# A change to a kernel

A Trainium2 kernel in Tile. Each change is traced through the code before it is run; then its result is given, and at the end why.

## The inputs

From the reference program:

~~~python
kernel_name = 'mk_conv_preact_d4_conv_nchw32_f53d75'
~~~

The reference program's inputs, by name, type and shape:

~~~text
x: float32 [8, 32, 256, 256]
L0_conv_w1: float32 [32, 32, 3, 3]
L0_conv_b1: float32 [32]
L0_conv_g1: float32 [32]
L0_conv_beta1: float32 [32]
L0_conv_w2: float32 [32, 32, 3, 3]
L0_conv_b2: float32 [32]
L0_conv_g2: float32 [32]
L0_conv_beta2: float32 [32]
L1_conv_t_grid: float32 [1, 256]
L1_conv_x_grid: float32 [1, 256]
L1_conv_wp1r: float32 [32, 32, 4]
L1_conv_wp1i: float32 [32, 32, 4]
L1_conv_wp2r: float32 [32, 32, 4]
L1_conv_wp2i: float32 [32, 32, 4]
L1_conv_wrr: float32 [32, 32, 4, 4]
L1_conv_wri: float32 [32, 32, 4, 4]
L2_conv_pn_g: float32 [32]
L2_conv_pn_b: float32 [32]
L2_conv_k1_ln_g: float32 [16]
L2_conv_k1_ln_b: float32 [16]
L2_conv_k1_ws: float32 [16, 128]
L2_conv_k1_wb: float32 [16, 16]
L2_conv_k1_bb: float32 [16]
L2_conv_k2_ln_g: float32 [16]
L2_conv_k2_ln_b: float32 [16]
L2_conv_k2_ws: float32 [16, 128]
L2_conv_k2_wb: float32 [16, 16]
L2_conv_k2_bb: float32 [16]
L2_conv_k3_ln_g: float32 [32]
L2_conv_k3_ln_b: float32 [32]
L2_conv_k3_ws: float32 [32, 256]
L2_conv_k3_wb: float32 [32, 32]
L2_conv_k3_bb: float32 [32]
L2_conv_k4_ln_g: float32 [32]
L2_conv_k4_ln_b: float32 [32]
L2_conv_k4_ws: float32 [32, 256]
L2_conv_k4_wb: float32 [32, 32]
L2_conv_k4_bb: float32 [32]
~~~

## The kernel

This version passes the check below. Parts that the changes do not touch are left out, as marked.

~~~python
import heapq
import math
from contextlib import ExitStack
import numpy as np
import concourse.bass as bass
import concourse.tile as tile
from concourse import mybir
from concourse._compat import with_exitstack
F32 = mybir.dt.float32
AF = mybir.ActivationFunctionType
ALU = mybir.AluOpType
AX = mybir.AxisListType
PSUM = bass.MemoryType.PSUM
DRAM = bass.MemoryType.DRAM
P = 128
NB = 8
NC = 32
# ... lines 18 to 20 left out
FD = 512
UN = 4 * FD
# ... lines 23 to 27 left out
NGRID = 8
# ... lines 29 to 35 left out
LOG_SET = "natural_log_exp_and_others"
# ... lines 37 to 42 left out
        self.stat = stat
        self.kept = {}
    def keep(self, name, pool=None):
        if name not in self.kept:
            src = self.ins[name]
            t = (pool or self.const).tile(list(src.shape), F32, name=f"k_{name}", tag=f"k_{name}", bufs=1)
            self.nc.sync.dma_start(t[:], src)
            if pool is not None:
                return t
            self.kept[name] = t
        return self.kept[name]
    def fill(self, name, value):
        if name not in self.kept:
            t = self.const.tile([P, 1], F32, name=f"f_{name}", tag=f"f_{name}")
            self.nc.gpsimd.memset(t[:], value)
            self.kept[name] = t
        return self.kept[name]
class Buf:
    def __init__(self, pool, shape, tag, bufs, late=0.0):
        self.pool, self.shape, self.tag, self.bufs, self.late = pool, shape, tag, bufs, late
        self.log = []
        self.users = 0
        self.held = False
        self.tile = None
    def __getitem__(self, key):
        return self.get()[key]
    def get(self):
        if self.tile is None:
            self.tile = self.pool.tile(self.shape, F32, name=self.tag, tag=self.tag, bufs=self.bufs)
        return self.tile
class Task:
    def __init__(self, rank, engine, took, fn, bufs, lag):
        self.rank, self.engine, self.took, self.fn, self.bufs, self.lag = rank, engine, took, fn, bufs, lag
        self.after = []
# ... lines 77 to 82 left out
        self.job = 0
    def add(self, engine, took, fn, reads=(), writes=(), sums=(), lag=None, lead=0.0):
        both = [(x, "r") for x in reads] + [(x, "w") for x in writes] + [(x, "s") for x in sums]
        both = [((x, None) if isinstance(x, Buf) else x, kind) for x, kind in both]
        bufs = list({id(x[0]): x[0] for x, _ in both}.values())
        task = Task((self.job - lead, len(self.tasks)), engine, took, fn, bufs, self.LAG if lag is None else lag)
        before = {}
        for (buf, part), kind in both:
            for other, p, k in buf.log:
                if (part is None or p is None or p == part) and (kind != k or kind == "w"):
                    before[id(other)] = other
            buf.log.append((task, part, kind))
        for other in before.values():
            if other is not task:
                other.after.append(task)
                task.left += 1
        for buf in bufs:
            if not buf.users and buf.tag is not None:
                turn = (self.job + buf.late, len(self.tasks))
                self.turns.setdefault(buf.tag, []).append((turn, id(buf)))
            buf.users += 1
        self.tasks.append(task)
# ... lines 105 to 110 left out
        count = 0
# ... lines 112 to 168 left out
        self.buf = buf
    def tile(self, shape, dtype, name, tag):
        return self.buf.get()
# ... lines 172 to 175 left out
    half = cx.stat.tile([P, n], F32, name="half", tag=f"half_{tag}", bufs=1)
# ... lines 177 to 179 left out
def combine_stats(cx, psum, mv, avg, eps, scale, bias, minus_mean=None):
# ... lines 181 to 194 left out
def flat(ap):
    return ap.rearrange("p a b -> p (a b)")
class Strip:
    def __init__(self, cx, plan, work, psum, wconv, bias, out, bn):
        self.cx, self.plan, self.work, self.psum = cx, plan, work, psum
        self.wconv, self.bias, self.out, self.bn = wconv, bias, out, bn
        self.gather, self.spread, self.halo = (cx.keep(n) for n in ("gather", "spread", "halo"))
# ... lines 202 to 206 left out
    def narrow(self, tag, bufs=1):
        return Buf(self.work, [P, FD], tag, bufs)
    @staticmethod
    def inner(pad, k, rows=UR, at=0):
        lo = 1 + UR * k + at
        return pad[:, lo : lo + rows, 1 : W + 1]
    def clear(self, pad):
        nc = self.cx.nc
        def go():
            nc.gpsimd.memset(pad[:, :, 0:1], 0.0)
            nc.gpsimd.memset(pad[:, :, W + 1 : W + 2], 0.0)
            nc.gpsimd.memset(pad[0:32, 0:1, :], 0.0)
            nc.gpsimd.memset(pad[96:128, RB + 1 : RB + 2, :], 0.0)
        self.plan.add("POOL", 2.0, go, [], [(pad, "border")])
    def norms(self, pn, sq, k):
        nc = self.cx.nc
        def go():
            for j in range(4):
                nc.tensor.matmul(
                    pn[32 * j : 32 * j + 32, :],
                    self.gather[:, k, :],
                    sq[:, j * FD : (j + 1) * FD],
                    start=k == 0,
                    stop=k == NU - 1,
                )
# ... lines 232 to 244 left out
        nc, plan = self.cx.nc, self.plan
# ... lines 246 to 270 left out
    def convolution(self, pad, b, k, w):
        nc, plan = self.cx.nc, self.plan
        acc = [Buf(self.psum, [P, 2, FD], "acc", 2) for _ in range(2)]
# ... lines 274 to 291 left out
            plan.add("PE", 3.6, lambda t=t: taps(range(3 * t, 3 * t + 3)), near + [w] * isinstance(w, Buf), acc)
# ... lines 293 to 312 left out
        for h in range(2):
# ... lines 314 to 319 left out
            plan.add(
                "DVE", 1.28,
                lambda pf=pf, h=h: nc.vector.tensor_tensor(
# ... lines 323 to 339 left out
    def cut(self, s, pn, lead=0.0):
        nc, plan = self.cx.nc, self.plan
# ... lines 342 to 349 left out
        nc, plan = self.cx.nc, self.plan
        w, p, z, f = (self.narrow(x) for x in ("w", "p", "z", "f"))
        act = lambda o, i, *a, **k: plan.add("ACT", 0.65, lambda: nc.scalar.activation(o[:], i[:], *a, **k), [i], [o])
        ts = lambda o, i, *a: plan.add("DVE", 0.4, lambda: nc.vector.tensor_scalar(o[:], i[:], *a), [i], [o])
        tt = lambda o, x, y, op: plan.add("DVE", 0.6, lambda: nc.vector.tensor_tensor(o[:], x[:], y[:], op), [x, y], [o])
        stt = lambda o, x, c, y, *ops: plan.add(
            "DVE", 0.6, lambda: nc.vector.scalar_tensor_tensor(o[:], x[:], c, y[:], *ops), [x, y], [o]
# ... lines 357 to 359 left out
        act(f, w, AF.Exp, scale=-0.5)
        act(w, w, AF.Exp, scale=0.5)
        ts(w, w, CLIP, None, ALU.min)
        act(p, w, AF.Ln, bias=1.0)
        act(z, w, AF.Ln, bias=1.0, scale=-1.0)
# ... lines 365 to 380 left out
    plan = strip.plan
# ... lines 382 to 384 left out
        for job in evenly(convs, prep):
# ... lines 386 to 390 left out
def first_pass(cx, x, v1):
# ... lines 392 to 395 left out
    with (
        cx.tc.tile_pool(name="padA", bufs=2) as padp,
        cx.tc.tile_pool(name="workA", bufs=2) as work,
        cx.tc.tile_pool(name="psA", bufs=2, space=PSUM) as psum,
    ):
        plan = Plan()
# ... lines 402 to 457 left out
def batch_norm(cx, bn, gamma, beta, tag):
    nc = cx.nc
    mv = cx.stat.tile([P, 2], F32, name="bmv", tag=f"bmv{tag}")
    nc.vector.bn_aggr(mv[:], bn[:])
    sb = cx.stat.tile([P, 2], F32, name="bsb", tag=f"bsb{tag}")
    with cx.tc.tile_pool(name=f"psBN{tag}", bufs=1, space=PSUM) as psum:
# ... lines 464 to 467 left out
def second_pass(cx, v1, sb, v2):
# ... lines 469 to 472 left out
    with (
        cx.tc.tile_pool(name="padB", bufs=2) as padp,
        cx.tc.tile_pool(name="workB", bufs=2) as work,
        cx.tc.tile_pool(name="psB", bufs=2, space=PSUM) as psum,
    ):
        plan = Plan()
# ... lines 479 to 523 left out
def third_pass(cx, v2, sb, x, x1):
    nc = cx.nc
    norms = cx.stat.tile([P, NB, 2], F32, name="norm1", tag="norm1")
    gather, spread = cx.keep("gather"), cx.keep("spread")
    sc, tb = sb[:, 0:1], sb[:, 1:2]
    with (
        cx.tc.tile_pool(name="workC", bufs=2) as work,
        cx.tc.tile_pool(name="psC", bufs=2, space=PSUM) as psum,
    ):
        plan = Plan()
        unit = lambda tag, bufs: Buf(work, [P, UN], tag, bufs)
        cols = lambda k: slice(k * UN, (k + 1) * UN)
        half = lambda h: slice(h * HF, (h + 1) * HF)
        def image(b):
            xin = x[b].rearrange("c (rb r) w -> rb c (r w)", rb=4)
            xout = x1[b].rearrange("c (rb r) w -> rb c (r w)", rb=4)
            gs = Buf(cx.stat, [P, 32, 6], "gs", 2)
            both = [Buf(psum, [P, FD], f"n{i}", 2) for i in range(2)]
            units = []
            def norms_of(sq, pn, k):
                def go():
                    for j in range(4):
                        nc.tensor.matmul(
                            pn[32 * j : 32 * j + 32, :],
                            gather[:, k, :],
                            sq[:, j * FD : (j + 1) * FD],
                            start=k == 0,
                            stop=k == NU - 1,
                        )
# ... lines 553 to 578 left out
                    "DVE", 0.5, lambda: nc.vector.tensor_scalar(o[:], i[:], *s), [i], [o], lead=1.0
                )
                tt = lambda o, i, j, op: plan.add(
                    "DVE", 0.6, lambda: nc.vector.tensor_tensor(o[:], i[:], j[:], op), [i, j], [o], lead=1.0
                )
                stt = lambda o, i, c, j, *ops: plan.add(
                    "DVE", 0.6, lambda: nc.vector.scalar_tensor_tensor(o[:], i[:], c, j[:], *ops), [i, j], [o], lead=1.0
# ... lines 586 to 609 left out
            def finish(k):
                v = units[k]
                xt = unit("xt", 6)
                plan.add("SP", 0.3, lambda: nc.sync.dma_start(xt[:], xin[:, :, cols(k)]), [], [xt], lag=16.0)
                for h in range(2):
                    pf = Buf(psum, [P, 2, FD], "f", 2)
                    def widen(pf=pf, h=h):
                        for t in range(2):
                            rows = slice(32 * (2 * h + t), 32 * (2 * h + t) + 32)
                            nc.tensor.matmul(pf[:, t, :], spread[rows, k, :], f[rows, :], start=True, stop=True)
                    plan.add("PE", 1.0, widen, [f], [pf])
                    plan.add(
                        "DVE", 1.28,
                        lambda pf=pf, h=h: nc.vector.tensor_tensor(v[:, half(h)], v[:, half(h)], flat(pf.get()), ALU.mult),
                        [pf], [(v, h)],
                    )
                plan.add("DVE", 2.29, lambda: nc.vector.tensor_tensor(xt[:], xt[:], v[:], ALU.add), [v], [xt])
                plan.add(
                    "DVE", 2.8,
                    lambda: [
                        nc.vector.bn_stats(gs[:, 4 * k + t, :], xt[:, t * FD : (t + 1) * FD]) for t in range(4)
                    ],
                    [xt], [(gs, k)],
                )
                plan.add("POOL", 1.0, lambda: nc.gpsimd.dma_start(xout[:, :, cols(k)], xt[:]), [xt], lag=16.0)
            def combine():
                mv = Buf(cx.stat, [P, 2], "mv", 2)
# ... lines 637 to 647 left out
        after = []
# ... lines 649 to 658 left out
def spread_norms(cx, norms):
# ... lines 660 to 662 left out
    with (
        cx.tc.tile_pool(name="spw", bufs=2) as work,
        cx.tc.tile_pool(name="spp", bufs=2, space=PSUM) as psum,
# ... lines 666 to 674 left out
def laplace_forward(cx, x1, norms, scratch):
    nc = cx.nc
    KP = NC * M1
    BL = 2 * FD
    with (
        cx.tc.tile_pool(name="g", bufs=1) as gp,
        cx.tc.tile_pool(name="wl", bufs=2) as work,
        cx.tc.tile_pool(name="pz", bufs=1, space=PSUM) as psum,
    ):
        plan = Plan()
# ... lines 685 to 698 left out
        acc = gp.tile([P, 2, NC, 2, M2], F32, name="racc", tag="racc")
        nc.vector.memset(acc[:], 0.0)
        two = lambda: Buf(psum, [P, 2, FD], "pz", 3)
        def poles(axis, blk):
            cols = slice(blk * BL, (blk + 1) * BL)
            wr, wi, den, tmp = (Buf(work, [P, BL], n, 2) for n in ("wr", "wi", "den", "tmp"))
            for t, part in ((wr, "r"), (wi, "i")):
                src = cx.ins[f"L1_conv_wp{axis + 1}{part}"].rearrange("(o i) k p -> o (i k p)", o=1)
# ... lines 707 to 723 left out
            for h in range(BL // FD):
# ... lines 725 to 748 left out
                part = lo // (4 * KP)
# ... lines 750 to 754 left out
        def channel(i):
            xs = Buf(work, [P, NB, W], "xs", 2)
# ... lines 757 to 763 left out
            zs = Buf(work, [P, 2, NC, NB, M1], "zs", 2)
            half = NB // 2
            for h in range(2):
                images = range(h * half, (h + 1) * half)
                def normed(images=images):
                    for b in images:
                        nc.scalar.activation(
                            xn[:, b, :], xs[:, b, 0:W:2], AF.Identity,
                            bias=norms[:, b, 1, i : i + 1], scale=norms[:, b, 0, i : i + 1],
                        )
# ... lines 774 to 809 left out
                plan.add("DVE", 0.4, lambda a=a, m=m: nc.vector.tensor_tensor(a, a, m[:], ALU.add), [m])
        jobs = [lambda a=a, k=k: poles(a, k) for a in range(2) for k in range(NC * KP // BL)]
        jobs += [lambda i=i: channel(i) for i in range(NC)]
        for job in jobs:
# ... lines 814 to 827 left out
def laplace_inverse(cx, x1, scratch, x2):
    nc = cx.nc
    BL = 4
    HK = NC // 2
    with (
        cx.tc.tile_pool(name="c1", bufs=1) as cp,
        cx.tc.tile_pool(name="e", bufs=2) as ep,
        cx.tc.tile_pool(name="wi", bufs=2) as work,
        cx.tc.tile_pool(name="pu", bufs=1, space=PSUM) as psum,
    ):
# ... lines 838 to 845 left out
        for c in range(2):
            for h in range(2):
                for b in range(NB):
                    src = scratch[c][b * M1 : (b + 1) * M1].rearrange("p (h k q) -> h k p q", h=2, q=M2)
# ... lines 850 to 859 left out
        st = cp.tile([P, NB, NC, 6], F32, name="st2", tag="st2")
        plan = Plan()
        es = {}
        def exponentials(blk):
# ... lines 864 to 867 left out
            at = lambda j: blk * BL + j
# ... lines 869 to 890 left out
                        "DVE", 1.2, lambda a=a, k=k: nc.vector.tensor_tensor(a[:], a[:], k[:], ALU.subtract), [k], [a]
# ... lines 892 to 911 left out
        def channel(i):
            blk, j = divmod(i, BL)
            ea, eb, ex = es[blk]
            xt = Buf(work, [P, NB, 2 * W], "xt", 3)
# ... lines 916 to 960 left out
def row_norms(cx, pool, psum, st):
# ... lines 962 to 994 left out
    mv = pool.tile([P, 2, NB], F32, name="rn_mv", tag="rn_mv")
# ... lines 996 to 1003 left out
CHAINS = ((-3.5, 4), (0.5, 4))
# ... lines 1005 to 1008 left out
B_OT, B_DT, B_SG, B_E, B_EN = 1, 2, 1, 5, 3
class Kan:
    def __init__(self, cx, k, pool, center, size, whole=False):
        nc = cx.nc
        self.size, self.center, self.whole = size, center, whole
        self.w = cx.keep(f"kw{k}", pool)
        vec = cx.keep(f"kv{k}", pool)
        self.bias = vec[:, 2:3]
        self.off = pool.tile([P, len(CHAINS) + 1], F32, name="off", tag=f"off{k}")
        for d, (c, _) in enumerate(CHAINS):
            nc.vector.tensor_scalar(self.off[:, d : d + 1], vec[:, 1:2], 1.75, -c, ALU.mult, ALU.add)
        nc.vector.tensor_scalar(self.off[:, -1:], vec[:, 1:2], 3.5, None, ALU.mult)
        self.spread = cx.keep(f"kg{k}", pool)
        nc.vector.tensor_scalar(self.spread[:], self.spread[:], 1.75, None, ALU.mult)
        for c, m in CHAINS:
            for e in range(1, m):
                j = int(c + 3.5) + e
                nc.vector.tensor_scalar(
                    self.w[:, j, :], self.w[:, j, :], math.exp(-2 * e * c - e * e), None, ALU.mult
                )
class Mixer:
    def __init__(self, cx, plan, work, psum, cp):
        self.cx, self.plan, self.work, self.psum = cx, plan, work, psum
# ... lines 1032 to 1037 stand in the diff
        nc, plan, work = self.cx.nc, self.plan, self.work
        gather = self.gather[size]
        sq = Buf(work, [P, 4, FD], "lsq", 1)
        xc = Buf(work, [P, 4, FD], "xc", 2)
        rs = Buf(work, [P, FD], "lrs", 2)
        half = lambda t, h: t[:, 2 * h : 2 * h + 2].rearrange("p i n -> p (i n)")
        def centre(pc, h):
            for j in range(1 if whole else 4):
                for t in range(2):
                    i = 2 * h + t
                    rows = slice(32 * i, 32 * i + 32)
                    if whole:
                        nc.tensor.matmul(pc[:, t, :], center[:], src[:, i * FD : (i + 1) * FD], start=True, stop=True)
                    else:
                        nc.tensor.matmul(
                            pc[32 * j : 32 * j + 32, t, :],
                            center[rows, :],
# ... lines 1055 to 1081 left out
        for h in range(2):
            pr = self.two(L_R)
            plan.add("PE", 1.2, lambda pr=pr, h=h: widen(pr, h), [rs], [pr], lead=LEAD)
            plan.add(
                "DVE", 1.28,
                lambda pr=pr, h=h: nc.vector.tensor_tensor(half(xc, h), half(xc, h), flat(pr.get()), ALU.mult),
                [pr], [(xc, h)], lead=LEAD,
            )
        return xc
    def front(self, kan, src):
        nc, plan, work = self.cx.nc, self.plan, self.work
        es = [Buf(work, [P, UN], "e", B_E) for _ in range(len(CHAINS) + 1)]
        xs = self.normed(src, kan.center, kan.size, 0.0, kan.spread, kan.whole)
        def square(d):
            exp = d == len(CHAINS)
            nc.scalar.activation(
                es[d][:], xs[:].rearrange("p i n -> p (i n)"), AF.Exp if exp else AF.Square,
                bias=kan.off[:, d : d + 1], scale=2.0 if exp else 1.0,
            )
# ... lines 1101 to 1132 stand in the diff
            add(kan.w[:, order(d, 0), :], es[d])
        last = dict(enumerate(es))
        def follow(d, e):
            n = Buf(work, [P, UN], "en", B_EN)
            prev = last[d]
            plan.add(
                "DVE", 2.29,
                lambda: nc.vector.scalar_tensor_tensor(n[:], es[-1][:], BIG, prev[:], ALU.min, ALU.mult),
                [es[-1], prev], [n],
            )
# ... lines 1143 to 1152 stand in the diff
        basis(1)
        for e in range(2, 4):
            follow(0, e)
# ... lines 1156 to 1174 stand in the diff
        cx.tc.tile_pool(name="io", bufs=2) as io,
# ... lines 1176 to 1193 stand in the diff
        for i in range(4):
# ... lines 1195 to 1211 stand in the diff
                (lambda t, i=i: t[32 * i : 32 * i + 32].rearrange("c (h w) -> c h w", w=W), src[i]) for i in range(4)
            ]
        def turned(dr, k):
            src = dr.rearrange("h c (i k w) -> k h c i w", i=4, w=W)[k]
            return [
                (lambda t, j=j, r=r: t[32 * j : 32 * j + 32].rearrange("c (i r w) -> r c i w", i=4, w=W)[r], src[2 * j + r])
                for j in range(4) for r in range(2)
            ]
        def load_rows(dr, name, b, k, tag, bufs, how):
            t = unit(io, tag, bufs)
            load([(lambda o=o: o(t), i) for o, i in how(dr[b], k)], [mem[name, b]], [t])
            return t
        scaled = {}
        def image_norm(b, k):
            if k == 0:
                scaled[b] = Buf(work, [P, NC], "cs", 2)
                plan.add(
                    "DVE", 0.2,
                    lambda: nc.vector.tensor_scalar(scaled[b][:], center[32][:], norms[:, b, 0:1], None, ALU.mult),
                    [], [scaled[b]],
                )
            xin = x2[b].rearrange("c (rb r) w -> rb c (r w)", rb=4)
# ... lines 1234 to 1240 stand in the diff
                    y[:], xs[:].rearrange("p i n -> p (i n)"), pn[:, 0:1], pn[:, 1:2], ALU.mult, ALU.add
                ),
                [xs], [y],
            )
            put = lambda dr, name, t: store(
# ... lines 1246 to 1260 stand in the diff
            at = lambda dr: dr[b][:, ch : ch + 16, k * UN : (k + 1) * UN].rearrange("h c q -> c h q")
            y, sg = unit(io, "yt", 2), unit(io, "st", 2)
            load([(lambda: y[:], at(ydr))], [mem["y", b]], [y])
            dmas = []
            for j in range(4):
                for i in range(4):
                    src = sdr[b][:, ch + 4 * i : ch + 4 * i + 4, k * UN + j * FD : k * UN + (j + 1) * FD]
                    dmas.append(
                        (lambda i=i, j=j: sg[32 * j : 32 * j + 32, i * FD : (i + 1) * FD], src.rearrange("h c q -> c h q"))
                    )
            load(dmas, [mem["s", b]], [sg])
            es = mixer.front(kans[1], y)
            acc = mixer.back(kans[1], es, sg)
            out = unit(io, "ot", B_OT)
            evacuate(acc, out, kans[1].bias)
            store([(at(adr), lambda: out[:])], [out], [(mem["a", b], (hf, k))])
        def along_rows(b, k):
            n = UN // 2
            tiles = []
            for dr, name, tag in ((ydr, "y", "yt"), (sdr, "s", "st")):
                t = Buf(io, [P, UN // P, 2, 64], tag, 2)
                src = dr[b].rearrange("h (c s) (k w) -> s (h c) k w", s=2, w=64)
# ... lines 1283 to 1288 left out
            order = [unit(io, "dt", B_DT), unit(work, "sg", B_SG)]
            def turn(t, px, h):
                for blk in range(8):
                    nc.tensor.transpose(
                        px[:, blk // 4, blk % 4 * P : blk % 4 * P + P],
                        t[:, 8 * h + blk].rearrange("p s c -> p (s c)"),
                        ident[:],
                    )
            for w in range(2):
                for h in range(2):
                    px = mixer.two(L_X1 if w else L_X0)
                    plan.add("PE", 1.0, lambda px=px, h=h, t=tiles[w]: turn(t, px, h), [tiles[w]], [px])
                    copy = nc.scalar.copy if w else nc.vector.tensor_copy
                    plan.add(
                        "ACT" if w else "DVE", 1.15 if w else 1.25,
                        lambda px=px, h=h, o=order[w], copy=copy: copy(o[:, half(h)], flat(px.get())),
                        [px], [(order[w], h)],
# ... lines 1306 to 1312 stand in the diff
            def turn_back(pd, g):
                for c in range(2):
                    to = pd.get()[:, c].rearrange("p (j i r) -> p j i r", j=4, i=4)
                    for i in range(4):
                        lo = i * FD + (2 * g + c) * P
                        nc.tensor.transpose(to[:, :, i, :], dc[:, lo : lo + P], ident[:])
            def ordered(pd, g, c, s):
                src = pd.get()[:, c].rearrange("p (j w s c) -> p s j w c", j=4, s=2, c=8)
                dst = ot.get().rearrange("p s (j k w c) -> p s k j w c", j=4, k=4, c=8)
                nc.vector.tensor_copy(dst[:, s, 2 * g + c], src[:, s])
            for g in range(2):
                pd = mixer.two(L_D)
                plan.add("PE", 1.2, lambda pd=pd, g=g: turn_back(pd, g), [dc], [pd])
                for c in range(2):
                    for s in range(2):
                        plan.add(
                            "DVE", 0.4, lambda pd=pd, g=g, c=c, s=s: ordered(pd, g, c, s), [pd], [(ot, (g, c, s))]
                        )
            dst = ddr[b].rearrange("h (c s) q -> s (h c) q", s=2)
            store(
# ... lines 1333 to 1344 stand in the diff
            zs[b, k] = at
        def fourth(b, k):
# ... lines 1347 to 1379 stand in the diff
                    lambda: combine_stats(
                        cx, View(pm), mv.get(), cx.keep("avg_gn"), GN_EPS, out_norms[:, b, 0:1], out_norms[:, b, 1:2]
                    ),
                    [mv], [pm],
                )
        norm = lambda b: [lambda k=k: image_norm(b, k) for k in range(NPIX // UN)]
        def maps12(b):
            jobs = [lambda hf=hf, k=k: down_columns(b, hf, k) for hf in range(2) for k in range(4)]
            return jobs + [lambda k=k: along_rows(b, k) for k in range(8)]
        def maps34(b):
            n = NPIX // UN
            jobs = [lambda: third(b, 0)]
            for k in range(1, n):
                jobs += [lambda k=k: third(b, k), lambda k=k: fourth(b, k - 1)]
            return jobs + [lambda: fourth(b, n - 1)]
        timed = []
        for b in range(NB):
            for at, some in ((b - 1 - SKEW, norm(b)), (b, maps12(b)), (b + 1 + SKEW, maps34(b))):
                timed += [(at + (i + 0.5) / len(some), len(timed) + i, job) for i, job in enumerate(some)]
        jobs = [job for _, _, job in sorted(timed)]
        for job in jobs:
            job()
            plan.job += 1
# ... lines 1403 to 1410 stand in the diff
    pairs = ((1, 1, 128, 1), (1, 0, 64, 2), (1, -1, 32, 4), (0, 1, 16, 8))
    with (
        cx.tc.tile_pool(name="cb", bufs=1) as cp,
        cx.tc.tile_pool(name="wp", bufs=2) as work,
        cx.tc.tile_pool(name="pp", bufs=8, space=PSUM) as psum,
    ):
        ident = cx.keep("ident", cp)
        mats = cp.tile([P, 9, P], F32, name="mats", tag="mats")
# ... lines 1419 to 1429 stand in the diff
            mean = vecs[:, 1, b : b + 1]
            edge = lambda rows, shape: mean[rows].unsqueeze(2).to_broadcast(shape)
            lo, hi = k * R - 1, k * R + R + 1
            a, z = max(lo, 0), min(hi, RB)
            nc.sync.dma_start(raw[:, a - lo : z - lo, 1 : W + 1], rows[:, a:z, :])
            if k == 0:
                nc.sync.dma_start(raw[32:128, 0, 1 : W + 1], rows[0:96, RB - 1, :])
                nc.gpsimd.tensor_copy(raw[0:32, 0:1, 1 : W + 1], edge(slice(0, 32), [32, 1, W]))
            if hi > RB:
                nc.sync.dma_start(raw[0:96, R + 1, 1 : W + 1], rows[32:128, 0, :])
                nc.gpsimd.tensor_copy(raw[96:128, R + 1 : R + 2, 1 : W + 1], edge(slice(96, 128), [32, 1, W]))
            for c in (0, W + 1):
                nc.gpsimd.tensor_copy(raw[:, :, c : c + 1], edge(slice(None), [P, R + 2, 1]))
            acc = [psum.tile([P, FD], F32, name="acc", tag="acc") for _ in range(4)]
            def add(m, rhs):
                for j in range(4):
                    for i in range(4):
                        part = slice(32 * i, 32 * i + 32)
                        nc.tensor.matmul(
                            acc[i][32 * j : 32 * j + 32, :],
                            mats[part, m, part],
                            rhs[part, 2 * j : 2 * j + 2, :],
                            start=m == 0,
                            stop=m == len(weights) - 1,
                        )
            def code(t):
                dy, dx, _, _ = pairs[t]
# ... lines 1457 to 1460 left out
                nc.vector.tensor_tensor(
                    d, raw[:, r0 + dy : R + 1 + dy, c0 + dx : c1 + dx], raw[:, r0 : R + 1, c0:c1], ALU.subtract
                )
                nc.scalar.activation(d, d, AF.Sigmoid, scale=vecs[:, 0, b : b + 1])
                if t == 0:
                    add(0, raw[:, 1 : R + 1, 1 : W + 1])
                add(2 * t + 1, s[:, 1 : R + 1, 1 : W + 1])
# ... lines 1468 to 1478 stand in the diff
                    nc.sync.dma_start(dst[:, :, at : at + FD], o[32 * j : 32 * j + 32])
            return [lambda t=t: code(t) for t in range(4)], finish
        finish = lambda: None
        with cx.tc.manual_schedule():
            for b in range(NB):
                for k in range(RB // R):
                    steps, after = unit(b, k)
                    for i, step in enumerate(steps):
                        step()
                        if i == 0:
                            finish()
                    finish = after
            finish()
@with_exitstack
def layers(ctx: ExitStack, tc: tile.TileContext, ins, out):
    const = ctx.enter_context(tc.tile_pool(name="const", bufs=1))
    stat = ctx.enter_context(tc.tile_pool(name="stat", bufs=1))
    dram = ctx.enter_context(tc.tile_pool(name="dram", bufs=1, space=DRAM))
    cx = Ctx(tc, ins, const, stat)
    image = lambda name, shape: [dram.tile(shape, F32, name=f"{name}{b}", tag=f"{name}{b}") for b in range(NB)]
    whole = lambda name: dram.tile([NB, NC, H, W], F32, name=name, tag=name)
    vec = cx.keep("vec0")
    x1 = whole("x1")
    with tc.tile_pool(name="l0", bufs=1) as cx.layer0:
        v1, v2 = image("v1_", [P, NPIX]), image("v2_", [P, NPIX])
        for n in ("gather", "spread", "halo"):
            cx.kept[n] = cx.keep(n, cx.layer0)
# ... lines 1506 to 1509 left out
        norms = third_pass(cx, v2, sb, ins["x"], x1)
    tc.strict_bb_all_engine_barrier()
    scratch = dram.tile([2, NB * M1, NC * M2], F32, name="res1", tag="res1")
    x2 = whole("x2")
    laplace_forward(cx, x1, spread_norms(cx, norms), scratch)
    norms = laplace_inverse(cx, x1, scratch, x2)
# ... lines 1516 to 1524 stand in the diff
    same = lambda key: (key[:, None] == key[None, :]).astype(f)
    ch = p % 32
    out = {"ident": np.eye(P, dtype=f)}
# ... lines 1528 to 1539 stand in the diff
    out["quarter"] = np.full((P, P), 0.25, f)
    out["pick"] = (ch[:, None] == np.arange(32)[None, :]).astype(f)
    gather = np.zeros((P, 8, 32), f)
    for t in range(8):
        gather[p, t, 4 * t + p // 32] = 1.0
    out["gather"] = gather
    out["spread"] = np.tile(gather.transpose(2, 1, 0), (4, 1, 1))
# ... lines 1547 to 1555 left out
    out["mask_k"] = (p[:, None] % 64 // M1 == np.arange(NC // 2)[None, :]).astype(f)
# ... lines 1557 to 1561 left out
    for rows, cols in where:
        out[np.ix_(rows, range(blocks.shape[0]), cols)] = blocks.transpose(1, 0, 2)
    return out
def _laid_out(a):
# ... lines 1566 to 1580 left out
    both = np.stack([np.stack([re, im], axis=3), np.stack([im, re], axis=3)], axis=2)
# ... lines 1582 to 1589 left out
    for k, (feat, block) in feature.items():
        ws, wb = a[f"L2_conv_k{k}_ws"], a[f"L2_conv_k{k}_wb"]
        o, i = wb.shape
        mats = np.concatenate([ws.reshape(o, i, NGRID).transpose(2, 1, 0), wb.T[None]], axis=0)
        where = []
        for blk in range(P // i):
            rows = np.flatnonzero(block == blk)
            where.append(rows[np.argsort(feat[rows])])
        whole = _block_diagonal(mats, [(r, r) for r in where])
        out[f"kw{k}"] = np.concatenate([whole[r : r + 32, :, r : r + 32] for r in range(0, P, 32)])
        vec = np.stack([a[f"L2_conv_k{k}_{n}"] for n in ("ln_g", "ln_b", "bb")], axis=1)
# ... lines 1601 to 1609 stand in the diff
    import concourse.bacc as bacc
    from concourse.bass_utils import run_bass_kernel_spmd
    arrays = {k: np.ascontiguousarray(v) for k, v in _laid_out({k: np.asarray(v) for k, v in inputs.items()}).items()}
    arrays.update(_constants())
    nc = bacc.Bacc("TRN2", target_bir_lowering=False, num_devices=1)
    ins = {k: nc.dram_tensor(f"in_{k}", v.shape, F32, kind="ExternalInput").ap() for k, v in arrays.items()}
    out = nc.dram_tensor("out_0", (NB, NC, H, W), F32, kind="ExternalOutput").ap()
# ... lines 1617 to 1620 left out
~~~

## The check

Each version is built for the chip and then run in the instruction-level simulator with its race detector on. The run must end, and the outputs must be finite and agree with the reference within bounds. A version can fail by a data race, a semaphore race, a deadlock, NaN or inf, wrong values, a read of memory that it has not written, or a refusal by the build. The simulator fills memory that was never written with NaN and refuses most reads of bytes that still belong to an earlier tile. Tile gives a tile its slot at its first write; tiles of one tag take their slots in the order in which the code first writes them, while other ready work may be reordered; a deadlock over slots is found when the kernel is built. The race detector takes semaphore waits and drains, with what follows from them, as order. Queue order serves between TensorE's matmuls and transposes, except in the row-tile case below; on another engine it does not order a compute instruction's write after an earlier compute instruction's read, whatever the distance. It also counts as data races, when nothing orders them, two engines on one PSUM bank and 32-partition quadrant, reads included; two matmuls from different row tiles of one tiling mode into one bank and quadrant; and two Pool instructions in which different Q7 cores both read or both write the same 16 partitions, the cores being counted from each operand's start partition. A wait on an engine's compute instruction covers its earlier compute instructions. Most reads of SBUF or PSUM bytes last written under another tensor's name are refused, padding included.

## Change 1, to the kernel above

~~~diff
--- before.py
+++ after.py
@@ -1032,6 +1032,7 @@
         self.gather = {n: cx.keep(f"gather{n}", cp) for n in (16, 32)}
         self.spread = cx.keep("spread32", cp)
         self.eps = cx.fill("ln_eps", LN_EPS)
+        self.silu_c = cx.keep("kws2", cp)
     def two(self, late=0.0):
         return Buf(self.psum, [P, 2, FD], "q", 2, late)
     def normed(self, src, center, size, bias, spread, whole=False):
@@ -1101,32 +1102,39 @@
         for d in (0, len(CHAINS)) + tuple(range(1, len(CHAINS))):
             plan.add("ACT", 1.95, lambda d=d: square(d), [xs], [es[d]], lead=LEAD2)
         return es
-    def back(self, kan, es, silu, extra=(), whole=None, turned=False):
+    def back(self, kan, es, silu, extra=(), windows=False):
         nc, plan, work = self.cx.nc, self.plan, self.work
-        acc = [Buf(self.psum, [P, FD], "acc", 4) for _ in range(4)]
+        acc = [Buf(self.psum, [P, 2, FD], "acc", 2) for _ in range(2)]
         count = [0]
         total = NGRID + 1 + len(extra)
-        def product(w, rhs, full):
-            for a in range(4):
-                for c in range(4):
-                    i, j = (a, c) if full and turned else (c, a)
-                    out = slice(32 * i, 32 * i + 32)
-                    rows = slice(None) if full else out
-                    bank, to = (j, i) if full and not turned else (i, j)
-                    cols = slice(j * FD, (j + 1) * FD)
+        def product(w, rhs):
+            for j in range(4):
+                for i in range(4):
+                    part = slice(32 * i, 32 * i + 32)
                     nc.tensor.matmul(
-                        acc[bank][32 * to : 32 * to + 32, :],
-                        w[rows, out] if w.shape[-1] == P else w[rows, :],
-                        rhs[rows, cols] if rhs.shape[-1] == UN else rhs[rows, :],
+                        acc[i // 2][32 * j : 32 * j + 32, i % 2, :],
+                        w[part, part] if w.shape[-1] == P else w[part, :],
+                        rhs[part, j * FD : (j + 1) * FD],
                         start=count[0] == 0,
                         stop=count[0] == total - 1,
                     )
             count[0] += 1
-        def add(w, buf, full=False):
-            plan.add(
-                "PE", 3.8 if full else 1.1,
-                lambda: product(w[:], buf[:], full), [buf] + [w] * isinstance(w, Buf), sums=acc,
-            )
+        def add(w, buf):
+            plan.add("PE", 1.15, lambda: product(w[:], buf[:]), [buf], sums=acc)
+        def silu_of_windows():
+            for o in range(2):
+                for j in range(4):
+                    for r in range(4):
+                        i = 2 * (r % 2) + (o + r // 2) % 2
+                        part = slice(32 * r, 32 * r + 32)
+                        nc.tensor.matmul(
+                            acc[i // 2][32 * j : 32 * j + 32, i % 2, :],
+                            self.silu_c[part, i % 2, :],
+                            silu[part, j * FD : (j + 1) * FD],
+                            start=count[0] == 0 and o == 0,
+                            stop=count[0] == total - 1 and o == 1,
+                        )
+            count[0] += 1
         order = lambda d, e: int(CHAINS[d][0] + 3.5) + e
         def basis(d):
             plan.add("ACT", 1.91, lambda: nc.scalar.activation(es[d][:], es[d][:], AF.Exp, scale=-1.0), [], [es[d]])
@@ -1143,10 +1151,10 @@
             last[d] = n
             add(kan.w[:, order(d, e), :], n)
         basis(0)
-        if whole is None:
+        if windows:
+            plan.add("PE", 2.4, silu_of_windows, [silu], sums=acc)
+        else:
             add(kan.w[:, NGRID, :], silu)
-        else:
-            add(whole[:], silu, True)
         for w, rhs in extra:
             add(w, rhs)
         follow(0, 1)
@@ -1156,19 +1164,19 @@
         for e in range(1, 4):
             follow(1, e)
         return acc
-    def silu(self, src, out):
+    def silu(self, *pairs):
         nc, plan = self.cx.nc, self.plan
-        plan.add("DVE", 1.25, lambda: nc.vector.tensor_scalar(out[:], src[:], -40.0, None, ALU.max), [src], [out])
-        act = lambda *a, **k: plan.add(
-            "ACT", 1.91, lambda: nc.scalar.activation(out[:], out[:], *a, **k), [], [out]
-        )
-        act(AF.Exp, scale=-1.0)
-        act(AF.Ln, bias=1.0)
-        act(AF.Exp, scale=-1.0)
-        plan.add("DVE", 2.29, lambda: nc.vector.tensor_tensor(out[:], out[:], src[:], ALU.mult), [src], [out])
+        def go():
+            for src, out in pairs:
+                nc.scalar.activation(out[:], src[:], AF.Sigmoid)
+            nc.scalar.preload_act_table_set(LOG_SET)
+        plan.add("ACT", 2.56 + 1.92 * len(pairs), go, [p[0] for p in pairs], [p[1] for p in pairs])
+        for src, out in pairs:
+            plan.add("DVE", 2.29, lambda out=out, src=src: nc.vector.tensor_tensor(out[:], out[:], src[:], ALU.mult), [src], [out])
 def mixing(cx, x2, norms, x3, ydr, sdr, adr, ddr):
     nc = cx.nc
     out_norms = cx.stat.tile([P, NB, 2], F32, name="norm3", tag="norm3")
+    out_bias = cx.stat.tile([P, NB], F32, name="bias3", tag="bias3")
     nc.scalar.preload_act_table_set(LOG_SET)
     with (
         cx.tc.tile_pool(name="cm", bufs=1) as cp,
@@ -1176,18 +1184,16 @@
         cx.tc.tile_pool(name="wm", bufs=2) as work,
         cx.tc.tile_pool(name="pm", bufs=1, space=PSUM) as psum,
     ):
-        center = {n: cx.keep(f"center_{n}", cp) for n in (16, 32, "c")}
+        center = {n: cx.keep(f"center_{n}", cp) for n in (16, 32, "c", "full32")}
         kans = {
-            k: Kan(cx, k, cp, center[c], n, c == "c") for k, n, c in ((1, 16, 16), (2, 16, "c"), (3, 32, 32), (4, 32, 32))
+            k: Kan(cx, k, cp, center[c], n, isinstance(c, str))
+            for k, n, c in ((1, 16, 16), (2, 16, "c"), (3, 32, 32), (4, 32, "full32"))
         }
-        silu_c, silu_4 = cx.keep("kws2", cp), cx.keep("kws4", cp)
-        ident, eye = cx.keep("ident", cp), cx.keep("eye", cp)
-        ones = cp.tile([P, 1], F32, name="ones", tag="ones")
-        nc.vector.memset(ones[:], 1.0)
+        ident = cx.keep("ident", cp)
         pn = cx.keep("pn", cp)
-        vecs = cp.tile([P, 3, NB], F32, name="vecs", tag="vecs")
+        vecs = cp.tile([P, 2, NB], F32, name="vecs", tag="vecs")
         nc.vector.tensor_scalar(vecs[:, 0, :], norms[:, :, 0], 1.0, None, ALU.add)
-        nc.vector.tensor_scalar(vecs[:, 1, :], norms[:, :, 1], kans[4].bias, None, ALU.add)
+        nc.vector.tensor_scalar(out_bias[:], norms[:, :, 1], kans[4].bias, None, ALU.add)
         pb = psum.tile([P, 2, FD], F32, name="pb", tag="q", bufs=2)
         nb = cp.tile([P, NB], F32, name="nb", tag="nb")
         nc.vector.tensor_copy(nb[:], norms[:, :, 1])
@@ -1195,17 +1201,17 @@
             nc.tensor.matmul(
                 pb[32 * i : 32 * i + 32, 0, :NB], center[32][:32, :], nb[:32, :], start=True, stop=True
             )
-        nc.vector.tensor_copy(vecs[:, 2, :], pb[:, 0, :NB])
+        nc.vector.tensor_copy(vecs[:, 1, :], pb[:, 0, :NB])
         plan = Plan()
         mixer = Mixer(cx, plan, work, psum, cp)
         unit = lambda pool, tag, bufs, late=0.0: Buf(pool, [P, UN], tag, bufs, late)
         half = lambda h: slice(h * HF, (h + 1) * HF)
         mem = {(n, b): Buf(None, None, None, 0) for n in "ysad" for b in range(NB)}
-        LOAD, STORE = 10.0, 8.0
+        LOAD, STORE = 12.0, 14.0
         def load(dmas, reads, bufs):
             plan.add("SP", 0.55 * len(dmas), lambda: [nc.sync.dma_start(o(), i) for o, i in dmas], reads, bufs, lag=LOAD)
         def store(dmas, bufs, writes):
-            plan.add("SP", 0.55 * len(dmas), lambda: [nc.sync.dma_start(o, i()) for o, i in dmas], bufs, writes, lag=STORE)
+            plan.add("POOL", 1.0 * len(dmas), lambda: [nc.gpsimd.dma_start(o, i()) for o, i in dmas], bufs, writes, lag=STORE)
         def by_row(dr, k):
             src = dr.rearrange("h c (i k w) -> k i c h w", i=4, w=W)[k]
             return [
@@ -1234,7 +1240,7 @@
             xt = unit(io, "xt", 2)
             load([(lambda: xt[:], xin[:, :, k * UN : (k + 1) * UN])], [], [xt])
             y, sg = unit(io, "yt", 2, L_Y), unit(io, "st", 2, L_Y)
-            xs = mixer.normed(xt, scaled[b], 32, vecs[:, 2, b : b + 1], mixer.spread)
+            xs = mixer.normed(xt, scaled[b], 32, vecs[:, 1, b : b + 1], mixer.spread)
             plan.add(
                 "DVE", 1.25,
                 lambda: nc.vector.tensor_scalar(
@@ -1246,15 +1252,21 @@
                 [(i, lambda o=o: o(t)) for o, i in turned(dr[b], k)], [t], [(mem[name, b], k)]
             )
             put(ydr, "y", y)
-            mixer.silu(y, sg)
-            put(sdr, "s", sg)
+            waiting.append((y, sg, lambda: put(sdr, "s", sg)))
+            if len(waiting) == 2:
+                silus()
+        waiting = []
+        def silus(*others):
+            mixer.silu(*(w[:2] for w in waiting), *others)
+            for _, _, put in waiting:
+                put()
+            waiting.clear()
         def evacuate(acc, out, bias):
-            for i in range(4):
-                c = slice(i * FD, (i + 1) * FD)
+            for h in range(2):
                 plan.add(
-                    "ACT", 0.65,
-                    lambda i=i, c=c: nc.scalar.activation(out[:, c], acc[i][:], AF.Identity, bias=bias),
-                    [acc[i]], [(out, i)], lead=0.5,
+                    "ACT", 1.11,
+                    lambda h=h: nc.scalar.activation(out[:, half(h)], flat(acc[h].get()), AF.Identity, bias=bias),
+                    [acc[h]], [(out, h)], lead=0.5,
                 )
         def down_columns(b, hf, k):
             ch = hf * 16
@@ -1306,7 +1318,7 @@
                     )
                 if w == 0:
                     es = mixer.front(kans[2], order[0])
-            acc = mixer.back(kans[2], es, order[1], whole=silu_c, turned=True)
+            acc = mixer.back(kans[2], es, order[1], windows=True)
             dc = unit(work, "en", B_EN)
             evacuate(acc, dc, kans[2].bias)
             ot = Buf(io, [P, 2, n], "ot", B_OT)
@@ -1333,12 +1345,12 @@
                 [(dst[s][:, k * n : (k + 1) * n], lambda s=s: ot[:, s, :]) for s in range(2)],
                 [ot], [(mem["d", b], k)],
             )
-        gs, diag, zs = {}, {}, {}
+        gs, zs = {}, {}
         def third(b, k):
-            y = load_rows(ydr, "y", b, k, "yt", 2, by_row)
-            sg = load_rows(sdr, "s", b, k, "st", 2, turned)
-            at = load_rows(adr, "a", b, k, "at", 2, turned)
-            dt = load_rows(ddr, "d", b, k, "dt", B_DT, turned)
+            y = load_rows(ydr, "y", b, k, "yt", 2, turned)
+            sg = load_rows(sdr, "s", b, k, "st", 2, by_row)
+            at = load_rows(adr, "a", b, k, "at", 2, by_row)
+            dt = load_rows(ddr, "d", b, k, "dt", B_DT, by_row)
             es = mixer.front(kans[3], y)
             acc = mixer.back(kans[3], es, sg, [(ident[:], at), (ident[:], dt)])
             evacuate(acc, at, kans[3].bias)
@@ -1347,33 +1359,35 @@
             cols = slice(k * UN, (k + 1) * UN)
             z = zs.pop((b, k))
             if k == 0:
-                diag[b] = Buf(work, [P, NC], "diag", 2)
-                plan.add(
-                    "DVE", 0.2,
-                    lambda: nc.vector.tensor_scalar(diag[b][:], eye[:], vecs[:, 1, b : b + 1], None, ALU.mult),
-                    [], [diag[b]],
-                )
                 gs[b] = Buf(cx.stat, [P, 32, 6], "gs", 2)
             xt = unit(io, "xt", 2)
             load([(lambda: xt[:], x2[b].rearrange("c (rb r) w -> rb c (r w)", rb=4)[:, :, cols])], [], [xt])
             sg = unit(work, "sg", B_SG)
-            mixer.silu(z, sg)
+            silus((z, sg))
             es = mixer.front(kans[4], z)
-            offset = Buf(None, None, None, 0)
-            offset.get = lambda: ones[:].to_broadcast([P, FD])
-            acc = mixer.back(kans[4], es, sg, [(diag[b], offset)], whole=silu_4)
-            def finish(i):
-                c = slice(i * FD, (i + 1) * FD)
-                nc.vector.scalar_tensor_tensor(
-                    xt[:, c], xt[:, c], vecs[:, 0, b : b + 1], acc[i][:], ALU.mult, ALU.add
-                )
-                nc.vector.bn_stats(gs[b][:, 4 * k + i, :], xt[:, c])
-            for i in range(4):
-                plan.add("DVE", 1.45, lambda i=i: finish(i), [acc[i]], [(xt, i), (gs[b], (k, i))])
+            acc = mixer.back(kans[4], es, sg)
+            for h in range(2):
+                plan.add(
+                    "DVE", 1.25,
+                    lambda h=h: nc.vector.scalar_tensor_tensor(
+                        xt[:, half(h)], xt[:, half(h)], vecs[:, 0, b : b + 1], flat(acc[h].get()), ALU.mult, ALU.add
+                    ),
+                    [acc[h]], [(xt, h)], lead=0.5,
+                )
+                plan.add(
+                    "DVE", 1.4,
+                    lambda h=h: [
+                        nc.vector.bn_stats(gs[b][:, 4 * k + i, :], xt[:, i * FD : (i + 1) * FD]) for i in (2 * h, 2 * h + 1)
+                    ],
+                    [(xt, h)], [(gs[b], (k, h))],
+                )
             store([(x3[b][:, cols], lambda: xt[:])], [xt], [])
             if k == NPIX // UN - 1:
                 mv = Buf(cx.stat, [P, 2], "mv", 2)
-                plan.add("DVE", 1.0, lambda: nc.vector.bn_aggr(mv[:], gs[b][:]), [gs[b]], [mv])
+                def whole():
+                    nc.vector.bn_aggr(mv[:], gs[b][:])
+                    nc.vector.tensor_tensor(mv[:, 0:1], mv[:, 0:1], out_bias[:, b : b + 1], ALU.add)
+                plan.add("DVE", 1.1, whole, [gs[b]], [mv])
                 pm = mixer.two(3.0)
                 plan.add(
                     "DVE", 4.0,
@@ -1403,8 +1417,8 @@
         cx.keep("avg_gn")
         with cx.tc.manual_schedule():
             plan.issue()
-    return out_norms
-def binary_pattern(cx, x3, norms, out):
+    return out_norms, out_bias
+def binary_pattern(cx, x3, norms, bias, out):
     nc = cx.nc
     R = 8
     n = R * W
@@ -1419,11 +1433,12 @@
         weights = [1.0] + [w / 255.0 for _, _, near, far in pairs for w in (near, -far)]
         for m, w in enumerate(weights):
             nc.vector.tensor_scalar(mats[:, m, :], ident[:], w, None, ALU.mult)
-        rest = cx.fill("rest", sum(p[3] for p in pairs) / 255.0)
-        vecs = cp.tile([P, 2, NB], F32, name="vecs", tag="vecs")
+        vecs = cp.tile([P, 3, NB], F32, name="vecs", tag="vecs")
         nc.vector.tensor_scalar(vecs[:, 0, :], norms[:, :, 0], 10.0, None, ALU.mult)
         nc.vector.reciprocal(vecs[:, 1, :], norms[:, :, 0])
         nc.vector.scalar_tensor_tensor(vecs[:, 1, :], vecs[:, 1, :], -1.0, norms[:, :, 1], ALU.mult, ALU.mult)
+        nc.vector.tensor_tensor(vecs[:, 1, :], vecs[:, 1, :], bias[:], ALU.subtract)
+        nc.vector.tensor_scalar(vecs[:, 2, :], bias[:], sum(p[3] for p in pairs) / 255.0, None, ALU.add)
         def unit(b, k):
             rows = x3[b].rearrange("p (r w) -> p r w", w=W)
             raw = work.tile([P, R + 2, W + 2], F32, name="raw", tag="raw", bufs=3)
@@ -1468,11 +1483,12 @@
                 add(2 * t + 2, s[:, 1 - dy : R + 1 - dy, 1 - dx : W + 1 - dx])
             def finish():
                 o = work.tile([P, 4, FD], F32, name="o", tag="o")
+                rest = vecs[:, 2, b : b + 1]
                 for i in range(4):
                     if i % 2:
-                        nc.vector.tensor_scalar(o[:, i, :], acc[i][:], rest[:], None, ALU.add)
+                        nc.vector.tensor_scalar(o[:, i, :], acc[i][:], rest, None, ALU.add)
                     else:
-                        nc.scalar.activation(o[:, i, :], acc[i][:], AF.Identity, bias=rest[:])
+                        nc.scalar.activation(o[:, i, :], acc[i][:], AF.Identity, bias=rest)
                 dst = out[b].rearrange("c (i r) w -> c i (r w)", i=4)
                 for j in range(4):
                     at = k * n + j * FD
@@ -1516,9 +1532,9 @@
     tc.strict_bb_all_engine_barrier()
     x3 = image("x3_", [P, NPIX])
     rows = [8, NC, 32 * W]
-    norms = mixing(cx, x2, norms, x3, *(image(n, rows) for n in ("y_", "s_", "a_", "d_")))
+    norms, bias = mixing(cx, x2, norms, x3, *(image(n, rows) for n in ("y_", "s_", "a_", "d_")))
     tc.strict_bb_all_engine_barrier()
-    binary_pattern(cx, x3, norms, out)
+    binary_pattern(cx, x3, norms, bias, out)
 def _constants():
     p = np.arange(P)
     f = np.float32
@@ -1528,12 +1544,13 @@
     for size in (16, 32):
         center = np.eye(P, dtype=f) - same(p // size) / f(size)
         out[f"center_{size}"] = np.concatenate([center[r : r + 32, r : r + 32] for r in range(0, P, 32)])
+        if size == 32:
+            out["center_full32"] = center
         if size == 16:
             out["center_c"] = center[p // 8 % 8 * 16 + p // 64 * 8 + p % 8]
         to = (p[:, None] // size == np.arange(32)[None, :]).astype(f)
         out[f"gather{size}"] = to / f(size)
     out["spread32"] = np.tile((p[:, None] // 32 == np.arange(32)[None, :]).astype(f).T, (4, 1))
-    out["eye"] = np.tile(np.eye(32, dtype=f), (4, 1))
     out["avg_gn"] = same(ch // 2) / f(8)
     out["avg_bn"] = same(ch) / f(4)
     out["avg_all"] = np.full((P, P), 1.0 / P, f)
@@ -1601,9 +1618,8 @@
         out[f"kv{k}"] = vec[feat]
         out[f"kg{k}"] = np.tile(np.where(p[None, :] // i == np.arange(32)[:, None], vec[feat, 0][None], 0), (4, 1))
         if k == 2:
-            out["kws2"] = np.ascontiguousarray(whole[p // 8 % 8 * 16 + p // 64 * 8 + p % 8, NGRID])
-        if k == 4:
-            out["kws4"] = np.ascontiguousarray(whole[:, NGRID])
+            silu = whole[p // 8 % 8 * 16 + p // 64 * 8 + p % 8, NGRID].reshape(4, 32, 4, 32)
+            out["kws2"] = np.concatenate([silu[r][:, 2 * (r % 2) : 2 * (r % 2) + 2] for r in range(4)])
     out["pn"] = np.tile(np.stack([a["L2_conv_pn_g"], a["L2_conv_pn_b"]], axis=1), (4, 1))
     return out
 def kernel(**inputs):
~~~

### Trace

1. Hunks in order.
- `Mixer.__init__`: `self.silu_c` = `kws2` in `cp`.
- `back`: `acc` becomes two PSUM tiles `[P, 2, FD]`, tag `acc`, 2 slots; `product` simplified; new `silu_of_windows`.
- `silu`: Sigmoid on several pairs, `preload_act_table_set`, DVE multiply.
- `mixing`: `out_bias` in `stat`; `center_full32`; `vecs` down to 2 rows; stores move from SP to the Pool queue.
- `image_norm`: silu deferred through `waiting` and `silus`, holding tags `yt`, `st`.
- `evacuate`: two ACT reads of two banks each.
- `third`: `by_row` and `turned` swapped.
- `fourth`: `diag` and `ones` matmul removed; bias added to `mv` instead.
- `binary_pattern`: takes `bias`; `vecs` has 3 rows.
- Host: `center_full32`, new `kws2` layout, `eye` and `kws4` removed.

2. PSUM space. `acc` was 4 slots of 1 bank and is now 2 slots of 2 banks; `q` takes 2 × 2 banks. The total is 8 banks as before. Each matmul output `acc[i // 2][..., i % 2, :]` is `[32, 512]` fp32, exactly one bank.

3. `product`. Row tile is `i` (`rhs[part, ...]`), bank is (`i // 2`, `i % 2`), quadrant is `j`. For j=0: i=0 writes acc0/0, i=1 acc0/1, i=2 acc1/0, i=3 acc1/1. Every row tile keeps its own bank, so bank i is written only by row tile i over all calls. `basis(0)` is added first, so `count[0] == 0` starts each bank × quadrant once.

4. `silu_of_windows`, run by hand with `i = 2 * (r % 2) + (o + r // 2) % 2`.
- o=0: r=0→i=0, r=1→2, r=2→1, r=3→3.
- o=1: r=0→1, r=1→3, r=2→0, r=3→2.
All are 32×32 tiles: `self.silu_c[part, i % 2, :]` is 32 rows by 32 columns, `silu[part, ...]` starts at partition 32r, the output starts at 32j. This is the same tiling mode as `product`.
Within one o and j the four row tiles go to four different banks, so no clash arises inside a group of four.

5. Do two row tiles write one bank and quadrant with nothing but queue order between them? Bank i=0 (`acc[0][0:32, 0, :]`), j=0: written at o=0 by r=0, rows 0:32, and at o=1 by r=2, rows 64:96. These are matmuls 0 and 18 of the function. Bank 1 gets r=2 then r=0, bank 2 gets r=1 then r=3, bank 3 gets r=3 then r=1, for every j. The preceding `product` also wrote bank 1 from row tile 1 and bank 2 from row tile 2; at o=0, j=0 bank 2 is written by r=1 and bank 1 by r=2. The following `product` from `follow(0, 1)` returns to row tile i.
The 32 matmuls are issued in one plain loop with no semaphore wait on TensorE's own completion and no drain between o=0 and o=1. Their inputs `silu` and `silu_c` come from ACT copies and a DMA; waits on those engines say nothing about the earlier matmuls. The Trainium skill, page "PSUM — Partial Sum Buffer", states that different row tiles cannot access one bank at the same time, that software has to synchronise them, and that two such writes raise a collision error or give wrong sums. The check withholds queue order across row tiles, whatever the distance. Tile gives two TensorE instructions queue order only, and both writes land in one tile `acc[0]`.
The removed code avoided this: with `full` it set `rows = slice(None)`, a 128-row tile, which is another tiling mode with a single row tile. The pair (o=0, r=0) and (o=1, r=2) is an unordered pair on one bank and quadrant, met in the first `along_rows(0, 0)` and on every schedule.

6. Flags and weights there. `count[0]` is 1, so `start` is false, and the bits were set by the first `product`; the sums accumulate. `kws2` row block r holds output blocks `2 * (r % 2)` and `+1`; `i % 2` selects output block i, since `i // 2 == r % 2`. Row `p` maps to `p // 8 % 8 * 16 + p // 64 * 8 + p % 8`: r=0 and r=2 both map to rows 0..63, output blocks 0 and 1; r=1 and r=3 map to 64..127, blocks 2 and 3. The shape `[128, 2, 32]` agrees.

7. Can the deferred silu deadlock the slots? `image_norm(b, 0)` leaves `y`, `sg` waiting; `y` holds one of 2 `yt` slots until the flush. For b=0, SKEW permitting, norm jobs come in consecutive pairs and `len(waiting) == 2` flushes, with both slots held by that pair and then freed. In steady state a `down_columns` or `third` job between them loads its own `y` into the other slot, uses it and frees it without depending on the waiting silu. The waiting `sg` is first written only at the flush, and `Plan` takes its turn at its first `add`. With 8 norm jobs per image a `fourth` flush can leave the eighth one waiting; it is flushed by a later `fourth` or norm job. If a load of `mem["s", b]` were added before that put, it would miss the dependency. `SKEW`, `L_Y` and `Plan.issue` are left out, so neither case can be settled.

8. Layouts of `third` and `fourth`. kans[3] centres per 32 block, which moves row tile i to quadrant j in the printed branch, while `sg`, `at`, `dt` must match the centred layout; hence `y` and the others use opposite loaders, as before with the roles swapped. kans[4] now centres whole, so `z`, `sg` and `xs` share one layout and `product` gives the one transposition: acc bank i, quadrant j meets `xt` column block i, partition block j. This fits `xt[:, half(h)]` against `flat(acc[h])`. Part of `normed` is left out.

9. Bias. `out_bias` is written by DVE before `plan.issue()` and lives in `stat`, which outlasts the barrier. A per-partition constant moves only the mean, so adding it to `mv[:, 0:1]` is exact. In `binary_pattern` the pad value becomes mean − bias, and the direct term has weight 1.0, so `vecs[:, 2, :]` = bias + rest restores it. The cross-partition halo rows need equal bias on p and p±32, which holds if `norms[:, :, 1]` and `kv4` depend on channel only.

10. Operands. The new `scalar_tensor_tensor` has one PSUM input; ACT reads 1024 fp32 from PSUM, inside the 4K free-size limit of the Trainium skill page "ScalarE: Activation LUTs". Pool DMAs move SBUF to DRAM with contiguous last dimensions. `center_full32` adds 512 B and `kws4` leaves 512 B.

11. Weighing. The row-tile pair of step 5 is certain on every schedule once the first `along_rows` runs. A slot deadlock at build would come earlier; it and a stale `s` read (step 7) are only possible and rest on lines left out. The version should build and then be stopped by a PSUM bank race in `silu_of_windows`.

Verdict before the run: it fails with a data race (chance of passing: 14 in 100).

### Result

The version failed with a data race.

~~~text
PsumBankConflict: PSUM bank conflict (core 0): PE WRITE(acc_36796) and the earlier PE WRITE(acc_36796) both use PSUM bank 5, partitions 0-31, and nothing orders them: the earlier instruction is PE instruction #25417 and engine PE is only synchronized with PE instructions through #25398. PSUM collision: two Tensor Engine matmuls from different row tiles (stationary operands at SBUF partitions 64 and 0, tiling mode 32x32) write the same PSUM bank quadrant (partitions 0-31 and 0-31) without ordering. The PE array runs different row tiles of one tiling mode concurrently; on trn2 this is NRT error 1004 (PSUM_COLLISION) at 4 or more fp32 columns per matmul and silently wrong sums at 1-2 columns.
Prior Instruction I-36800 :  PE Matmult out=[dt.float32@acc_36796_set+512:[[1024, 32], [1, 512]]] in=[dt.float32@sg_36774_set+131072:[[2048, 32], [1, 512]], dt.float32@k_kws2_34029_set+4128:[[64, 32], [1, 32]]] start_tensor_calc=True stop_tensor_calc=False tile_size=(32, 32) tile_position=(64, 0) 
Current Instruction I-36814 :  PE Matmult out=[dt.float32@acc_36796_set+512:[[1024, 32], [1, 512]]] in=[dt.float32@sg_36774_set:[[2048, 32], [1, 512]], dt.float32@k_kws2_34029_set+32:[[64, 32], [1, 32]]] start_tensor_calc=False stop_tensor_calc=False tile_size=(32, 32) tile_position=(0, 0) 
~~~

## Trying a fix

Step 5 found it: I-36800 is r=2, o=0 (position 64), I-36814 is r=0, o=1, both j=0, i=1 in `acc_36796`, waits reaching only #25398. I-36800's true start flag contradicts step 6's count of 1. One 128-row tile per output removes the pair.

~~~diff
--- before.py
+++ after.py
@@ -1123,16 +1123,13 @@
             plan.add("PE", 1.15, lambda: product(w[:], buf[:]), [buf], sums=acc)
         def silu_of_windows():
-            for o in range(2):
-                for j in range(4):
-                    for r in range(4):
-                        i = 2 * (r % 2) + (o + r // 2) % 2
-                        part = slice(32 * r, 32 * r + 32)
-                        nc.tensor.matmul(
-                            acc[i // 2][32 * j : 32 * j + 32, i % 2, :],
-                            self.silu_c[part, i % 2, :],
-                            silu[part, j * FD : (j + 1) * FD],
-                            start=count[0] == 0 and o == 0,
-                            stop=count[0] == total - 1 and o == 1,
-                        )
+            for j in range(4):
+                for i in range(4):
+                    nc.tensor.matmul(
+                        acc[i // 2][32 * j : 32 * j + 32, i % 2, :],
+                        self.silu_c[:, 32 * i : 32 * i + 32],
+                        silu[:, j * FD : (j + 1) * FD],
+                        start=count[0] == 0,
+                        stop=count[0] == total - 1,
+                    )
             count[0] += 1
         order = lambda d, e: int(CHAINS[d][0] + 3.5) + e
@@ -1619,6 +1616,5 @@
         out[f"kg{k}"] = np.tile(np.where(p[None, :] // i == np.arange(32)[:, None], vec[feat, 0][None], 0), (4, 1))
         if k == 2:
-            silu = whole[p // 8 % 8 * 16 + p // 64 * 8 + p % 8, NGRID].reshape(4, 32, 4, 32)
-            out["kws2"] = np.concatenate([silu[r][:, 2 * (r % 2) : 2 * (r % 2) + 2] for r in range(4)])
+            out["kws2"] = np.ascontiguousarray(whole[p // 8 % 8 * 16 + p // 64 * 8 + p % 8, NGRID])
     out["pn"] = np.tile(np.stack([a["L2_conv_pn_g"], a["L2_conv_pn_b"]], axis=1), (4, 1))
     return out
~~~

All 128 rows now reach each bank and quadrant in one matmul, the tile shape the passing kernel used beside 32x32 products, so no second row tile remains. Each output is started once even when this call comes first. `kws2` grows by 256 B per partition, back to its old size. The build already accepted the slots; what remains open is the change's bias, layout and deferred stores, which the stopped run did not finish. Chance of passing: 84 in 100.

The patched version passed the check.

The pass confirms the cure: one 128-row matmul per bank and quadrant leaves no two different 32-row tiles there, with no wait added, since the 32x32 products write each bank from one row tile only. It covers the bias, layouts and deferred stores only as a whole; no run tested those hunks alone, and the patched version was not run on a chip. The patch gives up the half-size `kws2` and the 32-row silu tiles; the rest of the change stays.

## Why change 1 failed

The rule is in the Trainium skill, page "PSUM — Partial Sum Buffer": different row tiles of one tiling mode may not write one bank and quadrant unsynchronised. It measured errors from 4 fp32 columns up; these matmuls write 512, so a chip is exposed too, though the failing version was not run on one. Before the change, `rows = slice(None)` gave this product a single 128-row tile.

The trace in hindsight. Step 5 decided it. It listed "Bank 1 gets r=2 then r=0", the reported pair (matmuls 2 and 16 of the function), though it led with 0 and 18.

Step 6 is false where it says "`count[0]` is 1, so `start` is false": `Plan.add` does not order `sums` tasks among themselves, so `silu_of_windows` could run first and did. Its "the bits were set by the first `product`" is false for the same reason. Step 5's "preceding `product`" therefore had not written this `acc`. Step 3's "`basis(0)` is added first, so" rests on the same mistaken order: added first is not run first. Here the o=0 matmuls carried the start, once for each bank and quadrant.

Steps 7 and 8 rested on left-out lines. The build of the failing version found no slot deadlock. The patched version keeps `silus` and the order of the jobs, and its pass shows no stale `s` read and no wrong layout under the check.

To carry over. When matmuls from several row tiles write PSUM, as after a 128-row matmul is split into 32-row tiles, list for each bank and quadrant the row tiles that write it over the whole loop and the neighbouring calls. Two different row tiles of one tiling mode there need a wait or a drain between them, or banks or quadrants of their own, or one row tile in their place, such as the 128-row tile in the patch; rotating the banks within a group of four does not order them.
